# A change to a kernel

A Trainium2 kernel in Tile for eight cores. Each change is traced through the code before it is run; then its result is given, and at the end why.

## The inputs

From the reference program:

~~~python
kernel_name = 'mk_seq_preln_d1_jaxref_r4_cf9b87'
~~~

The reference program's inputs, by name, type and shape, before any split over the cores:

~~~text
L0_attn_input_tensor: bfloat16 [4, 1024, 256]
L0_attn_ln_gamma: bfloat16 [256]
L0_attn_ln_beta: bfloat16 [256]
L0_attn_W_in: bfloat16 [256, 1160]
L0_attn_b_in: bfloat16 [1160]
L0_attn_A_log: bfloat16 [8]
L0_attn_D_skip: bfloat16 [8]
L0_attn_dt_bias: bfloat16 [8]
L0_attn_W_out: bfloat16 [512, 256]
L0_attn_b_out: bfloat16 [256]
L0_ffn_Wr: bfloat16 [8, 256]
L0_ffn_br: bfloat16 [8]
L0_ffn_Wl1: bfloat16 [8, 256, 1024]
L0_ffn_bl1: bfloat16 [8, 1024]
L0_ffn_Wl2: bfloat16 [8, 512, 256]
L0_ffn_bl2: bfloat16 [8, 256]
L0_ffn_biases_N: bfloat16 [8]
~~~

## The kernel

This version passes the check below. Parts that the changes do not touch are left out, as marked.

~~~python
import concourse.bass as bass
from concourse import mybir
F32 = mybir.dt.float32
BF = mybir.dt.bfloat16
ACT = mybir.ActivationFunctionType
OP = mybir.AluOpType
EPS = 1e-5
NT = 4
ORDERED = {mybir.EngineType.PE, mybir.EngineType.Activation, mybir.EngineType.DVE, mybir.EngineType.Pool}
def input_shard_spec():
    return {"L0_attn_input_tensor": (("core_a", "core_b"), "hbm", None)}
def kernel(tc, ins, outs):
    nc = tc.nc
    V, S, G, PE = nc.vector, nc.scalar, nc.gpsimd, nc.tensor
    out = outs[0]
    x = ins["L0_attn_input_tensor"]
    W_in, W_out = ins["L0_attn_W_in"], ins["L0_attn_W_out"]
    Wl1, Wl2 = ins["L0_ffn_Wl1"], ins["L0_ffn_Wl2"]
    with (
        tc.sbuf_pool(name="const", bufs=1) as cp,
        tc.sbuf_pool(name="work", bufs=2) as wp,
        tc.psum_pool(name="ps", bufs=1) as pp,
    ):
        def ps_t():
            return pp.tile([128, 1024], BF, tag="pt", name="pt", bufs=2)
        def ps_m(shape=(128, 512)):
            return pp.tile(list(shape), F32, tag="mm", name="mm", bufs=6)
        x_sb = cp.tile([128, NT, 256], BF, name="x_sb")
        xv = x[:, :, :].rearrange("b (c p) d -> p (b c) d", p=128)
        nc.sync.dma_start(out=x_sb[:, 0:2, :], in_=xv[:, 0:2, :])
        nc.scalar.dma_start(out=x_sb[:, 2:4, :], in_=xv[:, 2:4, :])
        w_in = cp.tile([128, 2, 1160], BF, name="w_in")
        w_inv = W_in[:, :].rearrange("(k p) n -> p k n", p=128)
        nc.scalar.dma_start(out=w_in[:, :, 512:1160], in_=w_inv[:, :, 512:1160])
        vec = cp.tile([4, 128], BF, name="vec")
        nc.sync.dma_start(out=vec[0:2, :], in_=ins["L0_attn_ln_gamma"][:].rearrange("(k p) -> k p", p=128))
        nc.sync.dma_start(out=vec[2:4, :], in_=ins["L0_attn_ln_beta"][:].rearrange("(k p) -> k p", p=128))
        srow = cp.tile([1, 32], BF, name="srow")
        nc.sync.dma_start(out=srow[:, 0:8], in_=ins["L0_attn_A_log"][:].unsqueeze(0))
        nc.sync.dma_start(out=srow[:, 8:16], in_=ins["L0_attn_D_skip"][:].unsqueeze(0))
        ones = cp.tile([128, 512], BF, name="ones")
        V.memset(ones[:], 1.0)
        o128 = ones[:, 0:128]
        mhalf = cp.tile([128, 4], F32, name="mhalf")
        V.memset(mhalf[:], -0.5)
        one1 = cp.tile([128, 1], F32, name="one1")
        V.memset(one1[:], 0.0)
        brow = cp.tile([128, 1160], BF, name="brow")
        V.memset(brow[:], 0.0)
        nc.sync.dma_start(out=brow[0:1, :], in_=ins["L0_attn_b_in"][:].unsqueeze(0))
        nc.sync.dma_start(out=brow[1:2, 1152:1160], in_=ins["L0_attn_dt_bias"][:].unsqueeze(0))
        w_cc = cp.tile([128, 2, 128], BF, name="w_cc")
        b_cc = cp.tile([128, 128], BF, name="b_cc")
        V.memset(b_cc[:], 0.0)
        for g in range(2):
            nc.sync.dma_start(out=w_cc[:, :, g * 64 : (g + 1) * 64], in_=w_inv[:, :, 1088:1152])
            nc.sync.dma_start(out=b_cc[0:1, g * 64 : (g + 1) * 64], in_=ins["L0_attn_b_in"][1088:1152].unsqueeze(0))
# ... lines 58 to 66 stand in the diff
            nc.sync.dma_start(
                out=wl1[:, 2 * q : 2 * q + 2, :, :],
                in_=Wl1[2 * q : 2 * q + 2, :, :].rearrange("e (k p) n -> p e k n", p=128),
            )
            nc.sync.dma_start(
                out=wl2[:, 2 * q : 2 * q + 2, :, :],
                in_=Wl2[2 * q : 2 * q + 2, :, :].rearrange("e (k p) n -> p e k n", p=128),
            )
        vec2 = cp.tile([64, 128], BF, name="vec2")
        wr = cp.tile([8, 256], BF, name="wr")
        bo = cp.tile([128, 272], BF, name="bo")
        V.memset(bo[:], 0.0)
        nc.sync.dma_start(out=bo[0:1, 0:256], in_=ins["L0_attn_b_out"][:].unsqueeze(0))
        nc.sync.dma_start(out=bo[0:1, 256:264], in_=ins["L0_ffn_br"][:].unsqueeze(0))
        nc.sync.dma_start(out=bo[0:1, 264:272], in_=ins["L0_ffn_br"][:].unsqueeze(0))
        nc.sync.dma_start(out=bo[1:2, 264:272], in_=ins["L0_ffn_biases_N"][:].unsqueeze(0))
        nc.sync.dma_start(out=wr[:], in_=ins["L0_ffn_Wr"][:, :])
        nc.sync.dma_start(out=vec2[:, :], in_=ins["L0_ffn_bl1"][:, :].rearrange("e (m p) -> (e m) p", p=128))
        load_experts(0)
        ident = cp.tile([128, 128], BF, name="ident")
        triU = cp.tile([128, 128], BF, name="triU")
        triS = cp.tile([128, 128], BF, name="triS")
        m1 = cp.tile([128, 128], BF, name="m1")
        triX = cp.tile([128, 128, 8], BF, name="triX")
        iotaX = cp.tile([128, 64, 8], BF, name="iotaX")
        flags = cp.tile([128, 2], F32, name="flags")
        V.memset(flags[:, 0:1], 0.0)
        V.memset(flags[:, 1:2], 1.0)
        st = cp.tile([128, NT, 6], F32, name="st")
        mv = cp.tile([128, NT, 2], F32, name="mv")
        rv = cp.tile([128, NT], F32, name="rv")
        u = cp.tile([128, NT, 256], BF, name="u")
        nT = cp.tile([128, 2, 512], BF, name="nT")
        vcol = cp.tile([128, 4], F32, name="vcol")
        bc = cp.tile([128, 16], F32, name="bc")
        eA = cp.tile([128, 8], F32, name="eA")
        D_bc = cp.tile([128, 8], BF, name="D_bc")
        dmy = cp.tile([128, 1], F32, name="dmy")
        dt = cp.tile([128, NT, 8], F32, name="dt")
        a = cp.tile([128, NT, 8], BF, name="a")
        ecs = cp.tile([128, 152], F32, name="ecs")
        dtw = cp.tile([128, 2, NT, 8], F32, name="dtw")
        xwF = cp.tile([128, NT, 8, 64], BF, name="xwF")
        DI = cp.tile([128, 8, 128], BF, name="DI")
        xs = cp.tile([128, NT, 8, 64], BF, name="xs")
        xw = cp.tile([128, 3, 8, 64], BF, name="xw")
        dtx = cp.tile([128, NT, 8, 64], BF, name="dtx")
        Bt = cp.tile([128, NT, 64], BF, name="Bt")
        BT = cp.tile([64, 512], BF, name="BT")
        CT = cp.tile([128, 512], BF, name="CT")
        dec = cp.tile([128, NT, 4], F32, name="dec")
        pdec = cp.tile([128, NT, 4], F32, name="pdec")
        H = cp.tile([128, 3, 256], F32, name="H")
        hp = cp.tile([128, 256], BF, name="hp")
        hb = cp.tile([128, NT, 256], BF, name="hb")
        Fb = cp.tile([128, 256], BF, name="Fb")
        aU = cp.tile([128, NT, 128, 8], BF, name="aU")
        M = cp.tile([128, NT, 8, 128], BF, name="M")
        sz = cp.tile([128, NT, 512], BF, name="sz")
        r1 = cp.tile([128, NT], F32, name="r1")
        nm1 = cp.tile([128, NT], F32, name="nm1")
        base = cp.tile([128, NT, 256], F32, name="base")
        every = cp.tile([128, 8, 256], BF, name="every")
        vcol2 = cp.tile([128, 64], F32, name="vcol2")
        wrT = cp.tile([128, 2, 16], BF, name="wrT")
        x1 = cp.tile([128, NT, 256], F32, name="x1")
        n2 = cp.tile([128, NT, 256], BF, name="n2")
        x2 = cp.tile([128, NT, 256], BF, name="x2")
        s2 = cp.tile([128, NT, 6], F32, name="s2")
        m2 = cp.tile([128, NT, 2], F32, name="m2")
        def spin(n, w=512):
            pw = ps_m()
            for _ in range(n):
                PE.matmul(pw[:, 0:w], lhsT=o128, rhs=ones[:, 0:w], start=True, stop=True)
        def tok(k, c):
            return nT[:, k, c * 128 : (c + 1) * 128]
        def proj(dst, c, lo, hi):
            PE.matmul(dst, lhsT=tok(0, c), rhs=w_in[:, 0, lo:hi], start=True, stop=False)
            PE.matmul(dst, lhsT=tok(1, c), rhs=w_in[:, 1, lo:hi], start=False, stop=False)
            PE.matmul(dst, lhsT=o128, rhs=brow[:, lo:hi], start=False, stop=True)
        def rows(t):
            return t.rearrange("p h d -> p (h d)")
        with tc.manual_schedule(engines=ORDERED):
# ... lines 150 to 152 left out
            G.iota(iotaX[:], pattern=[[1, 64], [0, 8]], base=-256, channel_multiplier=0,
                   allow_small_or_imprecise_dtypes=True)
            G.affine_select(out=ident[:], in_=o128, compare_op=OP.is_equal, fill=0.0, base=0,
                            pattern=[[-1, 128]], channel_multiplier=1)
            G.affine_select(out=triU[:], in_=o128, compare_op=OP.is_ge, fill=0.0, base=0,
                            pattern=[[1, 128]], channel_multiplier=-1)
            G.affine_select(out=m1[:], in_=o128, compare_op=OP.is_gt, fill=0.0, base=0,
                            pattern=[[-1, 128]], channel_multiplier=1)
            S.activation(out=dmy[:], in_=one1[:], func=ACT.Exp)
            for c in range(NT):
                V.bn_stats(out=st[:, c, :], in_=x_sb[:, c, :])
                if c % 2:
                    V.bn_aggr(out=mv[:, c - 1, :], in_=st[:, c - 1, :])
                    V.bn_aggr(out=mv[:, c, :], in_=st[:, c, :])
                    hs = slice(c - 1, c + 1)
                    V.tensor_scalar(out=rv[:, hs], in0=mv[:, hs, 1], scalar1=1.0 + EPS, scalar2=EPS * EPS,
                                    op0=OP.mult, op1=OP.add)
                    G.tensor_tensor(out=rv[:, hs], in0=rv[:, hs], in1=mhalf[:, 0:2], op=OP.pow)
            spin(6)
            pb = ps_m()
            PE.matmul(pb[:, 0:16], lhsT=ones[0:1, 0:128], rhs=srow[:, 0:16], start=True, stop=True)
            pt = ps_t()
            PE.transpose(pt[:, 0:4], vec[:, :], ident[0:4, 0:4])
            V.tensor_copy(out=vcol[:], in_=pt[:, 0:4])
            V.tensor_copy(out=bc[:], in_=pb[:, 0:16])
            V.tensor_copy(out=D_bc[:], in_=pb[:, 8:16])
            V.tensor_scalar(out=r1[:], in0=mv[:, :, 1], scalar1=EPS, scalar2=None, op0=OP.add)
            S.activation(out=eA[:], in_=bc[:, 0:8], func=ACT.Exp)
            S.activation(out=dmy[:], in_=eA[:, 0:1], func=ACT.Softplus)
            G.tensor_copy(out=triX[:], in_=triU[:].unsqueeze(2).to_broadcast([128, 128, 8]))
            G.tensor_tensor(out=r1[:], in0=r1[:], in1=mhalf[:], op=OP.pow)
            G.tensor_tensor(out=DI[:], in0=ident[:].unsqueeze(1).to_broadcast([128, 8, 128]),
                            in1=D_bc[:].unsqueeze(2).to_broadcast([128, 8, 128]), op=OP.mult)
            G.affine_select(out=triS[:], in_=o128, compare_op=OP.is_gt, fill=0.0, base=0,
                            pattern=[[1, 128]], channel_multiplier=-1)
            for hf in range(2):
                pt = ps_t()
                ptv = pt[:].rearrange("p (k t) -> p k t", k=2)
                for c in (2 * hf, 2 * hf + 1):
                    V.tensor_scalar(out=u[:, c, :], in0=x_sb[:, c, :], scalar1=mv[:, c, 0:1],
                                    scalar2=rv[:, c : c + 1], op0=OP.subtract, op1=OP.mult)
                for c in range(2):
                    for k in range(2):
                        PE.transpose(ptv[:, k, c * 128 : (c + 1) * 128],
                                     u[:, 2 * hf + c, k * 128 : (k + 1) * 128], ident[:])
                V.tensor_scalar(out=nT[:, 0, hf * 256 : (hf + 1) * 256], in0=ptv[:, 0, 0:256],
                                scalar1=vcol[:, 0:1], scalar2=vcol[:, 2:3], op0=OP.mult, op1=OP.add)
                S.activation(out=nT[:, 1, hf * 256 : (hf + 1) * 256], in_=ptv[:, 1, 0:256], func=ACT.Identity,
                             scale=vcol[:, 1:2], bias=vcol[:, 3:4])
                if hf == 0:
                    spin(3)
            px = {}
            def x_proj(c):
                px[c] = ps_m()
                proj(px[c][:], c, 512, 1024)
            pdt = ps_m()
            for c in (0, 1):
                proj(pdt[:, c * 8 : c * 8 + 8], c, 1152, 1160)
            x_proj(0)
            for c in (2, 3):
                proj(pdt[:, c * 8 : c * 8 + 8], c, 1152, 1160)
            S.activation(out=dt[:].rearrange("p c h -> p (c h)"), in_=pdt[:, 0:32], func=ACT.Softplus)
            V.scalar_tensor_tensor(out=a[:], in0=dt[:], scalar=-1.0, in1=eA[:].unsqueeze(1).to_broadcast([128, NT, 8]),
                                   op0=OP.mult, op1=OP.mult)
            x_proj(1)
            pBt = ps_m()
            for c in range(2):
                proj(pBt[:, c * 64 : (c + 1) * 64], c, 1024, 1088)
            pcs = ps_m()
            av = a[:].rearrange("p c h -> p (c h)")
            PE.matmul(pcs[:, 96:128], lhsT=m1[:], rhs=av, start=True, stop=False)
            for d in (1, 2, 3):
                PE.matmul(pcs[:, 96 : 128 - 8 * d], lhsT=o128, rhs=av[:, 8 * d : 32], start=False, stop=(d == 3))
            PE.matmul(pcs[:, 0:32], lhsT=triU[:], rhs=av, start=True, stop=True)
            PE.matmul(pcs[:, 32:64], lhsT=m1[:], rhs=av, start=True, stop=True)
            PE.matmul(pcs[:, 64:96], lhsT=o128, rhs=av, start=True, stop=True)
            for d in (1, 2, 3):
                PE.matmul(pcs[:, 120 + 8 * d : 152], lhsT=o128, rhs=av[:, 0 : 32 - 8 * d], start=(d == 1),
                          stop=(d == 3))
            S.activation(out=ecs[:], in_=pcs[:, 0:152], func=ACT.Exp)
            def ec(b, c):
                return ecs[:, 32 * b + 8 * c : 32 * b + 8 * c + 8]
            def a_tri(q, c):
                q.tensor_tensor(out=aU[:, c], in0=triX[:], in1=a[:, c, :].unsqueeze(1).to_broadcast([128, 128, 8]),
# ... lines 237 to 256 stand in the diff
                    PE.matmul(pF[64 * g : 64 * g + 64, 0:256], lhsT=Bt[:, c, :],
                              rhs=rows(xwF[:, c, 4 * g : 4 * g + 4, :]), start=(c == 0), stop=(c == 3))
            final_state(0)
            final_state(1)
            pB = ps_m()
            for k in range(2):
                PE.matmul(pB[0:64, :], lhsT=w_in[:, k, 1024:1088], rhs=nT[:, k, :], start=(k == 0), stop=False)
            PE.matmul(pB[0:64, :], lhsT=brow[:, 1024:1088], rhs=ones[:], start=False, stop=True)
            final_state(2)
            final_state(3)
            S.copy(out=Fb[:], in_=pF[:, 0:256])
            S.copy(out=BT[:], in_=pB[0:64, :])
# ... lines 269 to 277 stand in the diff
            for k in range(2):
# ... lines 279 to 344 stand in the diff
                                    op=OP.mult)
            def y_in(c):
                py[c] = ps_m()
                for h in range(8):
                    PE.matmul(py[c][:, h * 64 : (h + 1) * 64], lhsT=DI[:, h, :], rhs=xs[:, c, h, :], start=(h == 0),
                              stop=False)
                for h in range(8):
                    PE.matmul(py[c][:, h * 64 : (h + 1) * 64], lhsT=M[:, c, h, :], rhs=dtx[:, c, h, :], start=False,
                              stop=False)
# ... lines 354 to 359 stand in the diff
                for k in range(4):
                    PE.transpose(pt[:, k * 128 : (k + 1) * 128], ygs[c][:, k * 128 : (k + 1) * 128], ident[:])
# ... lines 362 to 379 stand in the diff
                r = R[hf]
                for c in (2 * hf, 2 * hf + 1):
                    V.bn_aggr(out=m2[:, c, :], in_=s2[:, c, :])
                r["rs"] = wp.tile([128, 2], F32, name="rs")
                V.tensor_scalar(out=r["rs"][:], in0=m2[:, 2 * hf : 2 * hf + 2, 1], scalar1=EPS, scalar2=None, op0=OP.add)
                G.tensor_tensor(out=r["rs"][:], in0=r["rs"][:], in1=mhalf[:, 0:2], op=OP.pow)
# ... lines 386 to 401 stand in the diff
                for i in range(2):
                    o = pr[:, i * 16 : i * 16 + 16]
                    PE.matmul(o, lhsT=o128, rhs=bo[:, 256:272], start=True, stop=False)
                    for k in range(2):
                        PE.matmul(o, lhsT=r["n2T"][:, k, i * 128 : (i + 1) * 128], rhs=wrT[:, k, :], start=False,
                                  stop=(k == 1))
                mx = wp.tile([128, 2, 8], F32, name="mx")
                mk = r["mk"] = wp.tile([128, 2, 8], BF, name="mk")
                for i in range(2):
                    V.max(out=mx[:, i, :], in_=pr[:, i * 16 + 8 : i * 16 + 16])
                V.tensor_tensor(out=mk[:], in0=pr[:, 0:32].rearrange("p (i b e) -> p i b e", i=2, b=2)[:, :, 1, :],
                                in1=mx[:, :, 1:2].to_broadcast([128, 2, 8]), op=OP.is_ge)
            def r_slots(hf):
                r = R[hf]
                pk = ps_m()
                PE.matmul(pk[:, 0:16], lhsT=triS[:], rhs=rows(r["mk"][:]), start=True, stop=True)
                pos = wp.tile([128, 2, 8], BF, name="pos")
                V.scalar_tensor_tensor(out=rows(pos[:]), in0=rows(r["mk"][:]), scalar=-256.0, in1=pk[:, 0:16],
                                       op0=OP.mult, op1=OP.add)
                P = r["P"] = wp.tile([128, 2, 64, 8], BF, name="P")
                for i in range(2):
                    V.tensor_tensor(out=P[:, i], in0=iotaX[:],
                                    in1=pos[:, i, :].unsqueeze(1).to_broadcast([128, 64, 8]), op=OP.is_equal)
            def r_gates(hf):
                r = R[hf]
                ms = wp.tile([128, 2, 8], F32, name="ms")
                sS = wp.tile([128, 2], F32, name="sS")
                th = wp.tile([128, 2, 8], F32, name="th")
                for i in range(2):
                    sc = r["pr"][:, i * 16 : i * 16 + 8]
# ... lines 432 to 439 stand in the diff
                for i in range(2):
                    c = 2 * hf + i
                    for k in range(2):
                        pg = ps_m()
                        PE.matmul(pg[:], lhsT=n2[:, c, k * 128 : (k + 1) * 128], rhs=rows(r["P"][:, i]), start=True,
                                  stop=True)
                        src = pg[:].rearrange("p (c e) -> p e c", e=8)
                        if k:
                            S.copy(out=xg[:, :, k, i, :], in_=src)
                        else:
                            V.tensor_copy(out=xg[:, :, k, i, :], in_=src)
            def r_scatter(hf):
                r = R[hf]
                Pw = wp.tile([128, 2, 64, 8], BF, name="Pw")
                PT = r["PT"] = wp.tile([128, 8, 128], BF, name="PT")
                pt = ps_t()
                for i in range(2):
                    V.tensor_tensor(out=Pw[:, i], in0=r["P"][:, i],
                                    in1=r["ew"][:, i, :].unsqueeze(1).to_broadcast([128, 64, 8]), op=OP.mult)
# ... lines 459 to 464 stand in the diff
                pa, pb = ps_m(), ps_m()
                for m in range(4):
                    for k in range(2):
                        PE.matmul(pa[:, m * 128 : (m + 1) * 128], lhsT=wl1[:, e, k, m * 128 : (m + 1) * 128],
                                  rhs=xe[:, k, :], start=(k == 0), stop=(k == 1))
                for m in range(4):
                    for k in range(2):
                        PE.matmul(pb[:, m * 128 : (m + 1) * 128],
                                  lhsT=wl1[:, e, k, 512 + m * 128 : 512 + (m + 1) * 128],
                                  rhs=xe[:, k, :], start=(k == 0), stop=(k == 1))
                hT = hTs[hf, e] = wp.tile([128, 4, 128], BF, name="hT")
                for m in range(4):
                    sa = wp.tile([128, 128], BF, name="sa", bufs=4)
                    j = e * 8 + m
                    S.activation(out=sa[:], in_=pa[:, m * 128 : (m + 1) * 128], func=ACT.Silu,
                                 bias=vcol2[:, j : j + 1])
# ... lines 481 to 498 stand in the diff
                        c = 2 * hf + i
                        V.tensor_tensor(out=x2[:, c, :], in0=acc[hf][i][:, 0:256], in1=x1[:, c, :], op=OP.add)
            ov = out[:, :, :].rearrange("b s d -> (b s) d").rearrange("(r c p) d -> p r c d", r=8, p=128)
            def send(hf):
                ga = cp.tile([128, 8, 512], BF, name=f"ga{hf}")
                with tc.collective(replica_groups=[list(range(8))], shared_outs=[ga[:]], sems=1) as cc:
                    (recv,) = cc.sems
                    inc = cc.remote_dma_broadcast_einops(
                        ga[:], x2[:, 2 * hf : 2 * hf + 2, :].rearrange("p c d -> p (c d)"), remote_sem=recv,
                        repeat="R p f -> S p R f")
                    cc.wait_inc(recv, inc, acquire=[ga[:]])
                gv = ga[:].rearrange("p r (c d) -> p r c d", c=2)
                for i in range(2):
# ... lines 512 to 532 stand in the diff
                PE.transpose(pt[:, 64 + k * 8 : 72 + k * 8], wr[:, k * 128 : (k + 1) * 128], ident[0:8, 0:8])
# ... lines 534 to 571 stand in the diff
                if n < 16:
                    up(*steps[n])
                if n in hooks:
                    hooks[n]()
                if 1 <= n < 17:
                    down(*steps[n - 1])
                if n >= 2:
                    scat(*steps[n - 2])
                if n == 9:
                    send(0)
            send(1)
~~~

## The check

Each version is built for the chip and then run in the instruction-level simulator with its race detector on. The run must end, and the outputs must be finite and agree with the reference within bounds. A version can fail by a data race, a semaphore race, a deadlock, NaN or inf, wrong values, a read of memory that it has not written, or a refusal by the build. The simulator fills memory that was never written with NaN and refuses most reads of bytes that still belong to an earlier tile. Tile gives a tile its slot at its first write; tiles of one tag take their slots in the order in which the code first writes them, while other ready work may be reordered; a deadlock over slots is found when the kernel is built.

## Change 1, to the kernel above

~~~diff
--- before.py
+++ after.py
@@ -58,9 +58,8 @@
         nc.sync.dma_start(out=w_in[:, :, 0:512], in_=w_inv[:, :, 0:512])
         w_out = cp.tile([128, 4, 256], BF, name="w_out")
         nc.sync.dma_start(out=w_out[:], in_=W_out[:, :].rearrange("(k p) n -> p k n", p=128))
-        bl2 = cp.tile([128, 8, 256], BF, name="bl2")
-        nc.sync.dma_start(out=bl2[:].rearrange("p e d -> p (e d)"),
-                          in_=ins["L0_ffn_bl2"][:, :].rearrange("e d -> (e d)").partition_broadcast(128))
+        bl2 = cp.tile([8, 256], BF, name="bl2")
+        nc.sync.dma_start(out=bl2[:], in_=ins["L0_ffn_bl2"][:, :])
         wl1 = cp.tile([128, 8, 2, 1024], BF, name="wl1")
         wl2 = cp.tile([128, 8, 4, 256], BF, name="wl2")
         def load_experts(q):
@@ -237,20 +236,43 @@
                                 op=OP.mult)
             a_tri(V, 0)
             a_tri(G, 3)
+            V.scalar_tensor_tensor(out=nm1[:], in0=mv[:, :, 0], scalar=-1.0, in1=r1[:], op0=OP.mult, op1=OP.mult)
+            V.tensor_scalar(out=r1[:], in0=r1[:], scalar1=1.0, scalar2=None, op0=OP.add)
+            def d_mats(c):
+                Ls[c] = wp.tile([128, 8, 128], BF, name="L", bufs=3)
+                for g in range(2):
+                    pD = ps_m()
+                    PE.matmul(pD[:], lhsT=m1[:], rhs=aU[:, c, 64 * g : 64 * g + 64, :].rearrange("p t h -> p (t h)"),
+                              start=True, stop=True)
+                    S.activation(out=Ls[c][:, :, 64 * g : 64 * g + 64], in_=pD[:].rearrange("p (t h) -> p h t", h=8),
+                                 func=ACT.Exp)
+            Ls = {}
             for b, k in ((0, 3), (1, 1)):
                 V.tensor_tensor(out=rows(dtw[:, b]), in0=rows(dt[:]), in1=ecs[:, 32 * k : 32 * k + 32], op=OP.mult)
             for c in (2, 3):
                 proj(pBt[:, c * 64 : (c + 1) * 64], c, 1024, 1088)
             S.copy(out=rows(Bt[:]), in_=pBt[:, 0:256])
-            for c in range(NT):
-                if c >= 2:
-                    x_proj(c)
+            def xw_final(c):
                 V.tensor_tensor(out=xwF[:, c], in0=px[c][:].rearrange("p (h d) -> p h d", h=8),
                                 in1=dtw[:, 0, c, :].unsqueeze(2).to_broadcast([128, 8, 64]), op=OP.mult)
                 S.copy(out=rows(xs[:, c]), in_=px[c][:])
-                if c < 3:
-                    G.tensor_tensor(out=xw[:, c], in0=xs[:, c],
-                                    in1=dtw[:, 1, c, :].unsqueeze(2).to_broadcast([128, 8, 64]), op=OP.mult)
+            def xw_chunk(c):
+                G.tensor_tensor(out=xw[:, c], in0=xs[:, c],
+                                in1=dtw[:, 1, c, :].unsqueeze(2).to_broadcast([128, 8, 64]), op=OP.mult)
+            def dtx_of(c):
+                G.tensor_tensor(out=dtx[:, c], in0=xs[:, c],
+                                in1=dt[:, c, :].unsqueeze(2).to_broadcast([128, 8, 64]), op=OP.mult)
+            x_proj(2)
+            for c in (1, 2, 3):
+                for g in range(2):
+                    ps = slice(64 * g, 64 * g + 64)
+                    G.tensor_copy(out=pdec[ps, c], in_=ecs[ps, 120 + 8 * c + 4 * g : 124 + 8 * c + 4 * g])
+            d_mats(0)
+            x_proj(3)
+            for c in range(NT):
+                xw_final(c)
+            xw_chunk(0)
+            xw_chunk(1)
             pF = ps_m()
             def final_state(c):
                 for g in range(2):
@@ -269,9 +291,7 @@
             V.tensor_copy(out=dec[0:64], in_=ecs[0:64, 64:96].rearrange("p (c h) -> p c h", h=8)[:, :, 0:4])
             V.tensor_copy(out=dec[64:128], in_=ecs[64:128, 64:96].rearrange("p (c h) -> p c h", h=8)[:, :, 4:8])
             a_tri(V, 1)
-            for e in (2, 4, 6):
-                V.tensor_copy(out=wl1[0:1, e, 0, 0:1], in_=Fb[0:1, 0:1])
-                V.tensor_copy(out=wl2[0:1, e, 0, 0:1], in_=Fb[0:1, 0:1])
+            V.tensor_copy(out=wl1[0:1, 2, 0, 0:1], in_=Fb[0:1, 0:1])
             for q in (1, 2, 3):
                 load_experts(q)
             pC = ps_m()
@@ -279,66 +299,52 @@
                 PE.matmul(pC[:], lhsT=w_cc[:, k, :], rhs=nT[:, k, :], start=(k == 0), stop=False)
             PE.matmul(pC[:], lhsT=b_cc[:], rhs=ones[:], start=False, stop=True)
             S.copy(out=CT[:], in_=pC[:])
-            with tc.collective(replica_groups=[list(range(8))], shared_outs=[every[:]], sems=1) as cc:
-                (recv,) = cc.sems
-                inc = cc.remote_dma_broadcast_einops(every[:], Fb[:], remote_sem=recv, repeat="R p f -> S p R f")
-                for c in range(NT):
-                    G.tensor_tensor(out=dtx[:, c], in0=xs[:, c],
-                                    in1=dt[:, c, :].unsqueeze(2).to_broadcast([128, 8, 64]), op=OP.mult)
-                for c in (1, 2, 3):
-                    for g in range(2):
-                        ps = slice(64 * g, 64 * g + 64)
-                        G.tensor_copy(out=pdec[ps, c], in_=ecs[ps, 120 + 8 * c + 4 * g : 124 + 8 * c + 4 * g])
-                cc.wait_inc(recv, inc, acquire=[every[:]])
             def decay(c):
                 cs = slice(c * 128, (c + 1) * 128)
-                L = wp.tile([128, 8, 128], BF, name="L")
-                for g in range(2):
-                    pD = ps_m()
-                    PE.matmul(pD[:], lhsT=m1[:], rhs=aU[:, c, 64 * g : 64 * g + 64, :].rearrange("p t h -> p (t h)"),
-                              start=True, stop=True)
-                    S.activation(out=L[:, :, 64 * g : 64 * g + 64], in_=pD[:].rearrange("p (t h) -> p h t", h=8),
-                                 func=ACT.Exp)
                 pG = ps_m()
                 PE.matmul(pG[:, 0:128], lhsT=BT[:, cs], rhs=CT[0:64, cs], start=True, stop=True)
                 Gm = wp.tile([128, 128], BF, name="Gm")
                 V.tensor_tensor(out=Gm[:], in0=pG[:, 0:128], in1=triU[:], op=OP.mult)
-                V.tensor_tensor(out=M[:, c, :, :], in0=L[:], in1=Gm[:].unsqueeze(1).to_broadcast([128, 8, 128]),
+                V.tensor_tensor(out=M[:, c, :, :], in0=Ls[c][:], in1=Gm[:].unsqueeze(1).to_broadcast([128, 8, 128]),
                                 op=OP.mult)
             def h4(t):
                 return t.rearrange("p (h d) -> p h d", h=4)
+            pSs = {}
+            def state_mm(c):
+                pSs[c] = ps_m()
+                for g in range(2):
+                    PE.matmul(pSs[c][64 * g : 64 * g + 64, 0:256], lhsT=Bt[:, c, :],
+                              rhs=rows(xw[:, c, 4 * g : 4 * g + 4, :]), start=True, stop=True)
             def state(c):
-                pS = ps_m()
-                for g in range(2):
-                    PE.matmul(pS[64 * g : 64 * g + 64, 0:256], lhsT=Bt[:, c, :],
-                              rhs=rows(xw[:, c, 4 * g : 4 * g + 4, :]), start=True, stop=True)
                 if c == 0:
-                    V.tensor_copy(out=H[:, 0, :], in_=pS[:, 0:256])
+                    V.tensor_copy(out=H[:, 0, :], in_=pSs[c][:, 0:256])
                 else:
                     t = wp.tile([128, 4, 64], F32, name="ht", bufs=5)
                     V.tensor_tensor(out=t[:], in0=h4(H[:, c - 1, :]),
                                     in1=dec[:, c, :].unsqueeze(2).to_broadcast([128, 4, 64]), op=OP.mult)
-                    V.tensor_tensor(out=H[:, c, :], in0=rows(t[:]), in1=pS[:, 0:256], op=OP.add)
+                    V.tensor_tensor(out=H[:, c, :], in0=rows(t[:]), in1=pSs[c][:, 0:256], op=OP.add)
             hts = {}
             def receive():
                 V.tensor_scalar(out=hp[:].unsqueeze(1),
                                 in0=every[:].rearrange("p (b z) f -> p b z f", z=2)[:, bass.ds(slot, 1), 0, :],
                                 scalar1=flags[:, bass.ds(half, 1)], scalar2=None, op0=OP.mult)
-                for c in (1, 2, 3):
-                    hts[c] = wp.tile([128, 4, 64], F32, name="ht", bufs=5)
-                    G.tensor_tensor(out=hts[c][:], in0=h4(hp[:]),
-                                    in1=pdec[:, c, :].unsqueeze(2).to_broadcast([128, 4, 64]), op=OP.mult)
+            def hp_decay(c):
+                hts[c] = wp.tile([128, 4, 64], F32, name="ht", bufs=5)
+                G.tensor_tensor(out=hts[c][:], in0=h4(hp[:]),
+                                in1=pdec[:, c, :].unsqueeze(2).to_broadcast([128, 4, 64]), op=OP.mult)
             def make_hb(c):
                 V.tensor_tensor(out=hb[:, c, :], in0=rows(hts[c][:]), in1=H[:, c - 1, :], op=OP.add)
-            tis, py, ygs, yTs = {}, {}, {}, {}
-            def inter(c):
+            tis, py, ygs, yTs, pIs, pos_ = {}, {}, {}, {}, {}, {}
+            def inter_mm(c):
                 cs = slice(c * 128, (c + 1) * 128)
-                pI = [ps_m(), ps_m()]
-                tis[c] = wp.tile([128, 8, 64], BF, name="ti", bufs=4)
+                pIs[c] = [ps_m(), ps_m()]
                 for g in range(2):
                     ps = slice(64 * g, 64 * g + 64)
                     st_in = hb[ps, c, :] if c else hp[ps, :]
-                    PE.matmul(pI[g][:, 0:256], lhsT=CT[ps, cs], rhs=st_in, start=True, stop=True)
+                    PE.matmul(pIs[c][g][:, 0:256], lhsT=CT[ps, cs], rhs=st_in, start=True, stop=True)
+            def inter(c):
+                pI = pIs[c]
+                tis[c] = wp.tile([128, 8, 64], BF, name="ti", bufs=4)
                 for g in range(2):
                     V.tensor_tensor(out=tis[c][:, 4 * g : 4 * g + 4, :], in0=h4(pI[g][:, 0:256]),
                                     in1=ec(0, c)[:, 4 * g : 4 * g + 4].unsqueeze(2).to_broadcast([128, 4, 64]),
@@ -354,6 +360,7 @@
             def y_out(c):
                 PE.matmul(py[c][:], lhsT=ident[:], rhs=rows(tis[c][:]), start=False, stop=True)
                 ygs[c] = wp.tile([128, 512], BF, name="yg")
+            def y_gate(c):
                 V.tensor_tensor(out=ygs[c][:], in0=py[c][:], in1=sz[:, c, :], op=OP.mult)
             def t_stage(c):
                 pt = ps_t()
@@ -362,18 +369,26 @@
                 yTs[c] = wp.tile([128, 4, 128], BF, name="yT")
                 S.copy(out=yTs[c][:].rearrange("p k t -> p (k t)"), in_=pt[:, 0:512])
             def base_of(c):
-                G.tensor_scalar(out=base[:, c, :], in0=x_sb[:, c, :], scalar1=r1[:, c : c + 1],
-                                scalar2=nm1[:, c : c + 1], op0=OP.mult, op1=OP.add)
+                if c < 2:
+                    S.activation(out=base[:, c, :], in_=x_sb[:, c, :], func=ACT.Identity, scale=r1[:, c : c + 1],
+                                 bias=nm1[:, c : c + 1])
+                else:
+                    G.tensor_scalar(out=base[:, c, :], in0=x_sb[:, c, :], scalar1=r1[:, c : c + 1],
+                                    scalar2=nm1[:, c : c + 1], op0=OP.mult, op1=OP.add)
+            pz = {}
+            def z_proj(c):
+                pz[c] = ps_m()
+                proj(pz[c][:], c, 0, 512)
             def z_gate(c):
-                pz = ps_m()
-                proj(pz[:], c, 0, 512)
-                S.activation(out=sz[:, c, :], in_=pz[:], func=ACT.Silu)
+                S.activation(out=sz[:, c, :], in_=pz[c][:], func=ACT.Silu)
             def o_stage(c):
                 po = ps_m()
                 for k in range(4):
                     PE.matmul(po[:, 0:256], lhsT=yTs[c][:, k, :], rhs=w_out[:, k, :], start=(k == 0), stop=False)
                 PE.matmul(po[:, 0:256], lhsT=o128, rhs=bo[:, 0:256], start=False, stop=True)
-                V.tensor_tensor(out=x1[:, c, :], in0=po[:, 0:256], in1=base[:, c, :], op=OP.add)
+                pos_[c] = po
+            def x_stage(c):
+                V.tensor_tensor(out=x1[:, c, :], in0=pos_[c][:, 0:256], in1=base[:, c, :], op=OP.add)
                 V.bn_stats(out=s2[:, c, :], in_=x1[:, c, :])
             R = {0: {}, 1: {}}
             def r_stats(hf):
@@ -386,16 +401,23 @@
             def r_norm(hf):
                 r = R[hf]
                 n2T = r["n2T"] = wp.tile([128, 2, 256], BF, name="n2T")
-                pt = ps_t()
                 for i in range(2):
                     c = 2 * hf + i
                     V.tensor_scalar(out=n2[:, c, :], in0=x1[:, c, :], scalar1=m2[:, c, 0:1],
                                     scalar2=r["rs"][:, i : i + 1], op0=OP.subtract, op1=OP.mult)
+            def r_trans(hf):
+                r = R[hf]
+                n2T = r["n2T"]
+                for i in range(2):
+                    c = 2 * hf + i
+                    pt = ps_t()
                     for k in range(2):
-                        PE.transpose(pt[:, k * 256 + i * 128 : k * 256 + (i + 1) * 128],
-                                     n2[:, c, k * 128 : (k + 1) * 128], ident[:])
-                V.tensor_copy(out=n2T[:, 0, :], in_=pt[:, 0:256])
-                S.copy(out=n2T[:, 1, :], in_=pt[:, 256:512])
+                        PE.transpose(pt[:, k * 128 : (k + 1) * 128], n2[:, c, k * 128 : (k + 1) * 128], ident[:])
+                    src = pt[:, 0:256].rearrange("p (k t) -> p k t", k=2)
+                    if i:
+                        S.copy(out=n2T[:, :, i * 128 : (i + 1) * 128], in_=src)
+                    else:
+                        V.tensor_copy(out=n2T[:, :, i * 128 : (i + 1) * 128], in_=src)
             def r_top(hf):
                 r = R[hf]
                 pr = r["pr"] = ps_m()
@@ -432,8 +454,10 @@
                     V.scalar_tensor_tensor(out=ms[:, i, :], in0=sc, scalar=-0.5, in1=r["mk"][:, i, :], op0=OP.mult,
                                            op1=OP.mult, accum_out=sS[:, i : i + 1])
                     S.activation(out=th[:, i, :], in_=sc, func=ACT.Tanh, bias=sS[:, i : i + 1])
-                r["ew"] = wp.tile([128, 2, 8], BF, name="ew")
-                V.tensor_scalar(out=r["ew"][:], in0=th[:], scalar1=0.5, scalar2=0.5, op0=OP.mult, op1=OP.add)
+                ew = wp.tile([128, 2, 8], F32, name="ew")
+                V.tensor_scalar(out=ew[:], in0=th[:], scalar1=0.5, scalar2=0.5, op0=OP.mult, op1=OP.add)
+                r["ew"] = wp.tile([128, 2, 8], BF, name="gw")
+                V.tensor_tensor(out=r["ew"][:], in0=ew[:], in1=r["mk"][:], op=OP.mult)
             def r_gather(hf):
                 r = R[hf]
                 xg = r["xg"] = wp.tile([128, 8, 2, 2, 64], BF, name="xg")
@@ -459,6 +483,11 @@
                     for e in range(8):
                         PE.transpose(pt[64 * i : 64 * i + 64, e * 128 : (e + 1) * 128], Pw[:, i, :, e], ident[:])
                 S.copy(out=PT[:].rearrange("p e t -> p (e t)"), in_=pt[:])
+                gT = r["gT"] = wp.tile([8, 2, 128], BF, name="gT")
+                pt = ps_t()
+                for i in range(2):
+                    PE.transpose(pt[0:8, i * 128 : (i + 1) * 128], r["ew"][:, i, :], ident[:])
+                S.copy(out=gT[:].rearrange("p i t -> p (i t)"), in_=pt[0:8, 0:256])
             xs_, ys, hTs, acc = {}, {}, {}, {}
             def up(hf, e):
                 xe = R[hf]["xg"][:, e].rearrange("p k i c -> p k (i c)")
@@ -481,18 +510,20 @@
                     V.scalar_tensor_tensor(out=hT[:, m, :], in0=pb[:, m * 128 : (m + 1) * 128],
                                            scalar=vcol2[:, j + 4 : j + 5], in1=sa[:], op0=OP.add, op1=OP.mult)
             def down(hf, e):
-                p = ps_m()
+                p = pp.tile([128, 512], F32, tag="pt", name="pd", bufs=2)
                 hT = hTs.pop((hf, e))
                 for m in range(4):
                     PE.matmul(p[:, 0:256], lhsT=hT[:, m, :], rhs=wl2[:, e, m, :], start=(m == 0), stop=(m == 3))
                 ys[hf, e] = wp.tile([128, 256], BF, name="ys", bufs=3)
-                V.tensor_tensor(out=ys[hf, e][:], in0=p[:, 0:256], in1=bl2[:, e, :], op=OP.add)
+                S.copy(out=ys[hf, e][:], in_=p[:, 0:256])
             def scat(hf, e):
                 if e == 0:
                     acc[hf] = [ps_m(), ps_m()]
+                    for i in range(2):
+                        PE.matmul(acc[hf][i][:, 0:256], lhsT=R[hf]["gT"][:, i, :], rhs=bl2[:], start=True, stop=False)
                 for i in range(2):
                     ps = slice(64 * i, 64 * i + 64)
-                    PE.matmul(acc[hf][i][:, 0:256], lhsT=R[hf]["PT"][ps, e, :], rhs=ys[hf, e][ps, :], start=(e == 0),
+                    PE.matmul(acc[hf][i][:, 0:256], lhsT=R[hf]["PT"][ps, e, :], rhs=ys[hf, e][ps, :], start=False,
                               stop=(e == 7))
                 if e == 7:
                     for i in range(2):
@@ -512,21 +543,83 @@
                     q = nc.sync if i else nc.scalar
                     q.dma_start(out=ov[:, :, 2 * hf + i], in_=gv[:, :, i])
             a_tri(V, 2)
-            decay(0)
-            state(0)
-            decay(1)
+            with tc.collective(replica_groups=[list(range(8))], shared_outs=[every[:]], sems=1) as cc:
+                (recv,) = cc.sems
+                inc = cc.remote_dma_broadcast_einops(every[:], Fb[:], remote_sem=recv, repeat="R p f -> S p R f")
+                xw_chunk(2)
+                dtx_of(0)
+                dtx_of(1)
+                d_mats(1)
+                state_mm(0)
+                decay(0)
+                state(0)
+                d_mats(2)
+                state_mm(1)
+                decay(1)
+                d_mats(3)
+                cc.wait_inc(recv, inc, acquire=[every[:]])
             receive()
+            hp_decay(1)
+            dtx_of(2)
+            inter_mm(0)
+            z_proj(0)
+            state(1)
+            state_mm(2)
+            z_proj(1)
             inter(0)
-            state(1)
+            z_gate(0)
+            y_in(0)
+            y_out(0)
+            make_hb(1)
+            hp_decay(2)
+            dtx_of(3)
+            hp_decay(3)
+            base_of(2)
+            base_of(3)
+            y_gate(0)
+            inter_mm(1)
+            z_gate(1)
+            base_of(0)
+            y_in(1)
+            t_stage(0)
+            inter(1)
+            y_out(1)
             decay(2)
-            make_hb(1)
-            inter(1)
+            z_proj(2)
+            y_gate(1)
+            base_of(1)
+            o_stage(0)
+            z_gate(2)
+            t_stage(1)
+            make_hb(2)
+            x_stage(0)
+            z_proj(3)
+            inter_mm(2)
             state(2)
+            o_stage(1)
+            z_gate(3)
+            inter(2)
+            x_stage(1)
+            r_stats(0)
+            y_in(2)
+            y_out(2)
             decay(3)
-            make_hb(2)
-            inter(2)
             make_hb(3)
+            r_norm(0)
+            y_gate(2)
+            r_trans(0)
+            inter_mm(3)
+            y_in(3)
+            r_top(0)
+            t_stage(2)
             inter(3)
+            r_slots(0)
+            y_out(3)
+            o_stage(2)
+            y_gate(3)
+            r_gather(0)
+            x_stage(2)
+            t_stage(3)
             pt = ps_t()
             PE.transpose(pt[:, 0:64], vec2[:, :], ident[0:64, 0:64])
             for k in range(2):
@@ -534,38 +627,9 @@
             V.tensor_copy(out=vcol2[:], in_=pt[:, 0:64])
             V.tensor_copy(out=wrT[:].rearrange("p k (b e) -> p k b e", b=2),
                           in_=pt[:, 64:80].rearrange("p (k e) -> p k e", k=2).unsqueeze(2).to_broadcast([128, 2, 2, 8]))
-            V.scalar_tensor_tensor(out=nm1[:], in0=mv[:, :, 0], scalar=-1.0, in1=r1[:], op0=OP.mult, op1=OP.mult)
-            V.tensor_scalar(out=r1[:], in0=r1[:], scalar1=1.0, scalar2=None, op0=OP.add)
-            z_gate(0)
-            z_gate(1)
-            for c in range(NT):
-                base_of(c)
-            y_in(0)
-            z_gate(2)
-            y_in(1)
-            z_gate(3)
-            y_out(0)
-            t_stage(0)
-            y_out(1)
-            o_stage(0)
-            y_in(2)
-            t_stage(1)
-            y_out(2)
-            o_stage(1)
-            r_stats(0)
-            y_in(3)
-            t_stage(2)
-            y_out(3)
-            r_norm(0)
-            o_stage(2)
-            t_stage(3)
-            r_top(0)
-            o_stage(3)
-            r_slots(0)
-            r_stats(1)
-            r_gather(0)
             r_gates(0)
-            hooks = {0: lambda: r_scatter(0), 2: lambda: r_norm(1), 3: lambda: r_top(1), 4: lambda: r_slots(1),
+            hooks = {0: lambda: (o_stage(3), x_stage(3), r_stats(1), r_scatter(0)), 1: lambda: r_norm(1),
+                     2: lambda: r_trans(1), 3: lambda: r_top(1), 4: lambda: r_slots(1),
                      5: lambda: r_gather(1), 6: lambda: (r_gates(1), r_scatter(1))}
             steps = [(hf, e) for hf in range(2) for e in range(8)]
             for n in range(18):
~~~

### Trace

1. Hunks in order.
 - `bl2` becomes `[8, 256]` with a plain load.
 - `nm1`/`r1` move earlier. `d_mats` (tag `L`, bufs=3) and the helpers `xw_final`, `xw_chunk` and `dtx_of` appear, and `pdec` moves up.
 - The six dummy writes to `wl1`/`wl2` become one.
 - The collective moves out; `state`, `inter`, `y_out`, `z_gate` and `o_stage` are split into matmul and evacuation parts.
 - `base_of` uses ScalarE for c<2. `r_norm` is split into `r_norm` and `r_trans`.
 - `ew` becomes F32, with a masked bf16 `gw`. `gT` `[8,2,128]` is added.
 - `down` takes tag `pt`; `scat` starts its group with a `gT` × `bl2` matmul.
 - The main sequence is rewritten, with `r_top(0)`, `r_slots(0)` and `r_gather(0)` now placed before the lines that build `vcol2` and `wrT`. The hooks change.

2. `bl2`. Do the shapes match? `lhsT=R[hf]["gT"][:, i, :]` is [8,128] and `rhs=bl2[:]` is [8,256], so K=8 and the output is [128,256], one half of a bank. The first matmul has `start=True`; those for e=0..7 have `start=False` and the last stops. Each `acc[hf][i]` has its own bank, so no other group's start clears its bits. `gT` is written in `r_scatter(0)` at n=0, and `scat(0,0)` runs at n=2. Closed by the `S.copy(out=gT...)` line.

3. `nm1`/`r1`. `nm1` must use r1 before the +1. The new text has `nm1` first, then `V.tensor_scalar(out=r1[:]...op0=OP.add)`, both on VectorE in that order. The `G.tensor_tensor(out=r1...pow)` stands earlier, so the order is right.

4. `L` slots. `d_mats` 0, 1 and 2 fill three slots; `d_mats(3)` needs the slot of `Ls[0]`, last read in `decay(0)`. Inside the collective `decay(0)` comes before `d_mats(2)`, and `d_mats(3)` follows `decay(1)`. The `aU` inputs: 0 by `a_tri(V, 0)`, 3 by `a_tri(G, 3)`, 1 by `a_tri(V, 1)`, 2 by `a_tri(V, 2)` just before the collective. All come before their reads.

5. Tag `mm`, six banks, around the projections. With `px0, px1, pBt, pcs, px2` live, `pD` for g=0 takes the sixth. The g=1 tile needs a release: `pcs` is read by the Exp into `ecs`, and `pBt` by `S.copy(out=rows(Bt[:])...)`, both ahead on ScalarE and not behind any `pD`. `px3` and `pF` then follow releases of the `pD` tiles and of `px0` (after `xw_final(0)`). No cycle shows here.

6. Tag `mm` after `receive()`. Live: `pSs[1]`, two of `inter_mm(0)`, `pz[0]`, `pSs[2]`, `pz[1]`, which is six. `py[0]` in `y_in(0)` is the seventh. Could VectorE be stuck behind it? `state(1)` and `inter(0)` stand before any VectorE use of `py[0]`, and free three banks. In `inter_mm(1)` the live set is `pSs[2]`, `pz[1]`, `py[0]` and two more, five. `pSs[2]` stays until `state(2)`, whose inputs H[:,1] and `dec` are ready. Later, `pr`, `py[3]`, `pk`, `po` and rotating `pg` stay within six, since `inter(3)` has read its pair before `r_slots(0)`.

7. Tag `pt`, two banks: BF 1024 columns is 2048 bytes, F32 512 columns is 2048 bytes. With six `mm` banks that makes eight, the whole of PSUM in the Trainium skill's PSUM page. Every `pt` user is evacuated by a copy right behind it, and `down`'s tile by `S.copy(out=ys...)`.

8. State chain. `make_hb(1)` reads H[:,0] from `state(0)` and `hts[1]` from `hp_decay(1)`. `make_hb(2)` reads H[:,1] from `state(1)`. `make_hb(3)` reads H[:,2] from `state(2)`. Each stands earlier, and `xw_chunk(2)` precedes `state_mm(2)`. `M[:, c]` and `dtx[:, c]` are made before each `y_in(c)`: for c=3, `decay(3)` and `dtx_of(3)` come well before `y_in(3)`.

9. `base`, `sz`, `yg`. `base_of(0)` precedes `x_stage(0)`; `z_gate(2)` precedes `y_gate(2)`. `yg` has two slots: `y_gate(2)` needs `t_stage(0)`, and `y_gate(3)` needs `t_stage(1)`, both placed before. No GpSimd operand is in PSUM: `hp`, `pdec`, `xs` and `x_sb` are SBUF tiles.

10. `wrT`. Who writes it before its first read? The reader is in `r_top`: `PE.matmul(o, lhsT=r["n2T"][:, k, i * 128 : (i + 1) * 128], rhs=wrT[:, k, :], ...)`. The only writer shown is `V.tensor_copy(out=wrT[:].rearrange(...), in_=pt[:, 64:80]...)`. In the old text that copy stood before `z_gate(0)`, and so before `r_top(0)`.

11. In the new text the order is `r_trans(0)`, `inter_mm(3)`, `y_in(3)`, `r_top(0)`, `t_stage(2)`, `inter(3)`, `r_slots(0)`, ..., `t_stage(3)`, then `pt = ps_t()`, the transposes of `vec2` and `wr`, then the copies to `vcol2` and `wrT`. So `r_top(0)` reads `wrT` with no write traced before it.

12. Could reordering save it? The block runs under `tc.manual_schedule(engines=ORDERED)` with PE and DVE in the set, so the transposes that feed `wrT` follow the four `r_top(0)` matmuls on PE. A dependence traced from program order makes the later copy wait for the read, not the read for the copy. `wrT` is a single `cp.tile` with no memset among the printed lines, unlike `bo` or `brow`. The first trip, i=0 and k=0, reads 128 × 16 bf16 values never written.

13. Does another unwritten read come first? `vcol2` is first read in `up(0,0)` at n=0, after its copy. `bo[:, 256:272]` is memset and loaded. `wr` and `vec2` are loaded by DMA. None.

14. Ranking. The `wrT` read is certain on every order the listed engines allow. It is a read of SBUF bytes without a writer, or of a tile that has no slot yet because its first write comes later. NaN in the router scores would only follow from it. The forecast is a failure on an unwritten read of `wrT` at `r_top(0)`; a build-time stop over the same cause is the lesser alternative.

Verdict before the run: it reads memory that it has not written, or goes out of bounds (chance of passing: 4 in 100).

### Result

The version read memory that it had not written, or went out of bounds.

~~~text
concourse.bass_interp.WorkerFailure: Worker process crashed during simulation: 1 (exit code 1), 2 (exit code 1), 3 (exit code 1), 4 (exit code 1), 5 (exit code 1), 6 (exit code 1), 7 (exit code 1), 8 (exit code 1)
Worker 1 raised RuntimeError: Attempt to read data for sbuf tensor wrT_195 (id: 66) accessed memory that's uninitialized
(The other workers' errors are in this exception's `raised`, and on stderr.)
~~~

## Trying a fix

Steps 10 to 12 found this fault. The uninitialized sbuf tensor `wrT_195` (id: 66) is the `wrT` tile, read by the matmuls of `r_top(0)`. Its only printed writer must precede that call; moving the five-statement build before `r_trans(0)` keeps the new stage order.

~~~diff
--- before.py
+++ after.py
@@ -608,4 +608,11 @@
             r_norm(0)
             y_gate(2)
+            pt = ps_t()
+            PE.transpose(pt[:, 0:64], vec2[:, :], ident[0:64, 0:64])
+            for k in range(2):
+                PE.transpose(pt[:, 64 + k * 8 : 72 + k * 8], wr[:, k * 128 : (k + 1) * 128], ident[0:8, 0:8])
+            V.tensor_copy(out=vcol2[:], in_=pt[:, 0:64])
+            V.tensor_copy(out=wrT[:].rearrange("p k (b e) -> p k b e", b=2),
+                          in_=pt[:, 64:80].rearrange("p (k e) -> p k e", k=2).unsqueeze(2).to_broadcast([128, 2, 2, 8]))
             r_trans(0)
             inter_mm(3)
@@ -621,11 +628,4 @@
             x_stage(2)
             t_stage(3)
-            pt = ps_t()
-            PE.transpose(pt[:, 0:64], vec2[:, :], ident[0:64, 0:64])
-            for k in range(2):
-                PE.transpose(pt[:, 64 + k * 8 : 72 + k * 8], wr[:, k * 128 : (k + 1) * 128], ident[0:8, 0:8])
-            V.tensor_copy(out=vcol2[:], in_=pt[:, 0:64])
-            V.tensor_copy(out=wrT[:].rearrange("p k (b e) -> p k b e", b=2),
-                          in_=pt[:, 64:80].rearrange("p (k e) -> p k e", k=2).unsqueeze(2).to_broadcast([128, 2, 2, 8]))
             r_gates(0)
             hooks = {0: lambda: (o_stage(3), x_stage(3), r_stats(1), r_scatter(0)), 1: lambda: r_norm(1),
~~~

`wrT` and `vcol2` are now written before `r_top(0)` and `up(0, 0)`. The added `pt` tile follows those of `t_stage(0)` and `t_stage(1)`, whose ScalarE copies stand earlier, and two VectorE copies free it, so two banks suffice. Tag `mm` is untouched and its recount stays within six. What remains is a second fault that the early stop hid, in the reordered collective or in the new `gT` and `bl2` path. Chance of passing: 86 in 100.

The patched version passed the check.

The run confirms that the late build of `wrT` was the fault and that nothing else in the change fails the check; the patched version was not run on a chip. The patch cures the fault. It gives up only the late place of the build: its transposes and two copies now stand ahead of `r_trans(0)` on PE and VectorE.

## Why change 1 failed

The rule comes from the message and the check: bytes must be written before they are read. Before the change, the inline block that fills `wrT` stood ahead of `z_gate(0)` and so of every router call. Program order alone gave that protection.

A chip would be harmed (not run): PE would multiply by whatever SBUF held, so the first half's top-2 choice and gates would come from garbage.

The trace in hindsight. Step 10 asked who writes `wrT` before its first read, steps 11 and 12 gave the order and why it cannot be reversed; these decided it.

Step 5: "`px3` and `pF` then follow releases of the `pD` tiles and of `px0`". With six banks, the second `pD` takes one of the banks of `pBt` and `pcs`, and `px3` can take the other without a `pD` release; `pF` is the one that needs a release of a `pD` tile or of a `px` tile.

Step 7: "Every `pt` user is evacuated by a copy". The `nT` tiles leave through `V.tensor_scalar` and `S.activation`.

Step 12: "the four `r_top(0)` matmuls". There are six, 2 × (1 + 2); four of them read `wrT`.

The result settles step 14's alternative: the build went through and the simulator met the read. The patched version confirms the cause, since of the calls that the block moved across, from `r_trans(0)` to `t_stage(3)`, only `r_top(0)` reads `wrT`.

To carry over. When a change reorders a sequence of helper calls, list the tiles that each moved helper reads and check that the code which writes them, here the inline block filling `wrT`, still stands before the first call that reads them.
